# A change to a kernel

A Trainium2 kernel in raw Bass. Each change is traced through the code before it is run; then its result is given, and at the end why.

## The inputs

From the reference program:

~~~python
kernel_name = 'mk_vit_tower_d1_tok_img1024_r4_a1b711'
~~~

The reference program's inputs, by name, type and shape:

~~~text
x: float32 [16, 512, 256, 4]
L0_tok_weight: float32 [256, 4]
L0_tok_weighted_sum: float32 [256, 256]
L0_attn_wq: float32 [256, 1024]
L0_attn_wk: float32 [256, 1024]
L0_attn_wv: float32 [256, 1024]
L0_attn_wo: float32 [1024, 256]
L0_attn_proj: float32 [64, 64]
L0_attn_w1: float32 [256, 1024]
L0_attn_b1: float32 [1024]
L0_attn_w2: float32 [1024, 256]
L0_attn_b2: float32 [256]
L0_attn_g1: float32 [256]
L0_attn_beta1: float32 [256]
L0_attn_g2: float32 [256]
L0_attn_beta2: float32 [256]
L0_ffn_gate_w: float32 [9, 256]
L0_ffn_dyn_gate_w: float32 [8, 128, 256]
L0_ffn_dyn_up_w: float32 [8, 128, 256]
L0_ffn_dyn_down_w: float32 [8, 256, 128]
L0_ffn_sh_gate_w: float32 [1, 512, 256]
L0_ffn_sh_up_w: float32 [1, 512, 256]
L0_ffn_sh_down_w: float32 [1, 256, 512]
~~~

## The kernel

This version passes the check below. Parts that the changes do not touch are left out, as marked.

~~~python
import math
from contextlib import ExitStack
import concourse.bass as bass
from concourse import mybir
F32 = mybir.dt.float32
F16 = mybir.dt.float16
U32 = mybir.dt.uint32
ALU = mybir.AluOpType
ACT = mybir.ActivationFunctionType
AX = mybir.AxisListType
P = 128
T = 512
SEQS = 16
D = 256
DT = D // P
XK = 8
HEADS = 16
DH = 64
QT = HEADS * DH // P
VW = DH + 1
CH = 4
EPS = 1e-5
DEN_EPS = 1e-6
HALF = T // 2
XS = XK // 2
# ... lines 26 to 33 stand in the diff
TOK_SCALE = 256.0
V_SCALE = 64.0
WO_SCALE = 64.0
PHI_DOWN = 16.0
QK_SCALE = 1 / PHI_DOWN
def count(i, per, k):
    return i * per + k
def units(u, per, k):
    return count(u[0], 2 * per, u[1] * per + k)
def after(u, n):
    return u[0] + (u[1] + n) // 2, (u[1] + n) % 2
def some(value):
    return type(value) is not int or value > 0
def exp_ln_tables(nc, act):
    act.add_instruction(mybir.InstLoadActFuncSet(name=nc.get_next_instruction_name(), act_func_set_id=EXP_LN_SET))
def causal_mask(nc, gp, mask, made, n):
    gp.memset(mask, 1.0).then_inc(made, 1)
    gp.wait_ge(made, n + 1)
    gp.affine_select(out=mask, in_=mask, compare_op=ALU.is_ge, fill=0.0, base=0,
                     pattern=[[1, P]], channel_multiplier=-1).then_inc(made, 1)
def identity(nc, gp, ident, made, n):
    gp.memset(ident, 0.0).then_inc(made, 1)
    gp.wait_ge(made, n + 1)
    gp.affine_select(out=ident, in_=ident, compare_op=ALU.not_equal, fill=1.0, base=0,
                     pattern=[[-1, P]], channel_multiplier=1).then_inc(made, 1)
def attention_phase(nc, io):
    with ExitStack() as ctx:
        def sb(name, shape, dt=F32):
            return ctx.enter_context(nc.sbuf_tensor(name, [P, *shape], dt))
        def sem(name):
            return ctx.enter_context(nc.semaphore(name))
        tok_h, tok_l = sb("tok_h", [XK, D], F16), sb("tok_l", [XK, D], F16)
        qk_h, qk_l = sb("qk_h", [DT, 2 * QT * P], F16), sb("qk_l", [DT, 2 * QT * P], F16)
        wv_h, wv_l = sb("wv_h", [DT, HEADS * DH], F16), sb("wv_l", [DT, HEADS * DH], F16)
        wo_h, wo_l = sb("wo_h", [QT, D], F16), sb("wo_l", [QT, D], F16)
        ones = sb("ones", [P])
        ident = sb("ident", [P], F16)
        mask = sb("mask", [P])
        block_mask = sb("block_mask", [2, 2, VW])
        g1 = sb("g1", [DT])
        b1 = sb("b1", [DT])
        with ExitStack() as pre:
            def tmp(name, shape, dt=F32):
                return pre.enter_context(nc.sbuf_tensor(name, [P, *shape], dt))
            ws = tmp("ws", [DT, D])
            wd = tmp("wd", [4, D])
            tok_w = tmp("tok_w", [2, D])
            wqkT = tmp("wqkT", [2 * QT, D])
            proj2 = tmp("proj2", [P])
            qk_w = tmp("qk_w", [2, P])
            wv_w = tmp("wv_w", [DT, HEADS * DH])
            wo_w = tmp("wo_w", [QT, D])
            ps = [pre.enter_context(nc.psum_tensor(f"pre_ps{i}", [P, 512], F32)) for i in range(2)]
            loaded = pre.enter_context(nc.semaphore("w_loaded"))
            made = pre.enter_context(nc.semaphore("const_made"))
            zeroed = pre.enter_context(nc.semaphore("proj_zeroed"))
            tok_mul = pre.enter_context(nc.semaphore("tok_mul"))
            tok_hi = pre.enter_context(nc.semaphore("tok_hi"))
            tok_lo = pre.enter_context(nc.semaphore("tok_lo"))
            qk_mm = pre.enter_context(nc.semaphore("qk_mm"))
            qk_hi = pre.enter_context(nc.semaphore("qk_hi"))
# ... lines 95 to 97 left out
            with nc.Block() as block:
# ... lines 99 to 130 left out
                def _(act):
# ... lines 132 to 138 left out
                    nc.scalar.activation(wo_h[:, :, :], wo_w[:, :, :], ACT.Copy, scale=WO_SCALE).then_inc(vo_hi, 1)
# ... lines 140 to 145 left out
                def _(ve):
# ... lines 147 to 163 left out
                    nc.vector.scalar_tensor_tensor(wo_l[:, :, :], wo_w[:, :, :], WO_SCALE, wo_h[:, :, :],
# ... lines 165 to 171 left out
        xs = sb("xs", [XS, 2, HALF])
        xh, xl = sb("xh", [XS, 2, HALF], F16), sb("xl", [XS, 2, HALF], F16)
        hT = sb("hT", [DT, HALF])
        xc = sb("xc", [DT, HALF])
        sq = sb("sq", [DT, HALF])
        lnt = sb("lnt", [HALF])
        r0 = sb("r0", [HALF])
        r1 = sb("r1", [HALF])
        x0 = sb("x0", [DT, HALF])
        tn = sb("tn", [DT, HALF])
        nh, nl = sb("nh", [DT, T], F16), sb("nl", [DT, T], F16)
        ez, rz, fz = sb("ez", [2, 2, HALF]), sb("rz", [2, 2, HALF]), sb("fz", [2, 2, HALF])
# ... lines 184 to 192 left out
        on = sb("on", [2, 4, DH])
        oh, ol = sb("oh", [2, 4 * DH], F16), sb("ol", [2, 4 * DH], F16)
        ot = sb("ot", [2, QT, T], F16)
        at = sb("at", [DT, HALF])
        def bank(name, dt=F32):
            return ctx.enter_context(nc.psum_tensor(name, [P, 2048 // (4 if dt == F32 else 2)], dt))
        pM = bank("pM")
        pF = [bank("pF0"), bank("pF1")]
        pS = bank("pS")
        pO = [bank("pO0"), bank("pO1")]
        pT = bank("pT", F16)
        pKV = bank("pKV")
        x_loaded = [sem(f"x_loaded{i}") for i in range(XS)]
        xh_ready, xl_ready, tok_done = sem("xh_ready"), sem("xl_ready"), sem("tok_done")
        h_ready, mean_done, xc_ready, sq_ready, var_done = (
            sem("h_ready"), sem("mean_done"), sem("xc_ready"), sem("sq_ready"), sem("var_done"))
        rs_step = sem("rs_step")
        x0_ready, tn_ready, nh_ready, nl_ready = sem("x0_ready"), sem("tn_ready"), sem("nh_ready"), sem("nl_ready")
        h_stored, x0_stored = sem("h_stored"), sem("x0_stored")
        qk_done, e_ready, z_read, f_ready, fh_ready, fl_ready = (
            sem("qk_done"), sem("e_ready"), sem("z_read"), sem("f_ready"), sem("fh_ready"), sem("fl_ready"))
        v_done, vh_ready, vl_ready, v_ones = sem("v_done"), sem("vh_ready"), sem("vl_ready"), sem("v_ones")
        s_done, sm_ready, sh_ready, sl_ready = sem("s_done"), sem("sm_ready"), sem("sh_ready"), sem("sl_ready")
        o_done, dn_ready, rd_ready, on_ready, oh_ready, ol_ready = (
            sem("o_done"), sem("dn_ready"), sem("rd_ready"), sem("on_ready"), sem("oh_ready"), sem("ol_ready"))
        turned, turn_read = sem("turned"), sem("turn_read")
        kv_done, kvt_ready, kva_ready, kvh_ready, kvl_ready = (
            sem("kv_done"), sem("kvt_ready"), sem("kva_ready"), sem("kvh_ready"), sem("kvl_ready"))
        at_done, at_ready, at_stored = sem("at_done"), sem("at_ready"), sem("at_stored")
        NKV = 4 * (CH - 1)
        UNITS = 2 * SEQS
        def quad_heads(q):
            return [8 * (q // 2) + q % 2 + 2 * k for k in range(4)]
        def score_place(h):
            return 2 * (h // 8) + h % 2, (h % 8) // 2
        def key_turn(i, c, part):
            return count(i, TURNS, 6 * c + 2 * part + 1)
        def output_turn(i, c, g):
            return count(i, TURNS, 6 * c + (2, 4, 5, 6)[g] if c < CH - 1 else 6 * c + g + 1)
        def run(engine, steps):
            def step(name, *args):
                if name in steps:
                    steps[name](*args)
            def use(u, what, bank, before):
                kind, n = what
                if kind == "p":
                    step("project", after(u, -1), before)
                elif kind == "f":
                    step("features", after(u, 1), n, bank, before)
                else:
                    step("values", after(u, 1), n, bank, before)
            def finish(u, what, bank):
                if what[0] == "f":
                    step("phi", after(u, 1), what[1], bank)
                elif what[0] == "p":
                    step("project_read", after(u, -1))
            def norm(u, s):
                if s < XS:
                    step("mix", u, s)
                    if s < XS - 1:
# ... lines 253 to 274 stand in the diff
                return slots
            def unit(u, start=False, mix=True, last=False):
                i, h = u
                slots = dense(start, last)
                if mix:
# ... lines 280 to 333 stand in the diff
                step("scores_split", 0, 0, q)
            unit((0, 0), start=True)
            unit((0, 1))
            with engine.Fori(1, SEQS - 1) as i:
                unit((i, 0))
                unit((i, 1))
            unit((SEQS - 1, 0), mix=False)
            unit((SEQS - 1, 1), mix=False, last=True)
            step("turn", SEQS - 1, CH - 1, 2)
            step("turn", SEQS - 1, CH - 1, 3)
            step("project", (SEQS - 1, 1), ("p", 0, 1))
            step("project_read", (SEQS - 1, 1))
        block = ctx.enter_context(nc.Block())
        @block.sync
        def _(sp):
            def load(u, k):
                if some(units(u, XS, k + 1 - XS)):
                    sp.wait_ge(xh_ready, units(u, XS, k + 1 - XS))
                    sp.wait_ge(xl_ready, units(u, XS, k + 1 - XS))
                sp.dma_start(xs[:, k, :, :].rearrange("p a n -> p (a n)"),
                             io["x"].rearrange("(s h) k p n -> s h k p n", h=2)[u[0], u[1], k]).then_inc(x_loaded[k], 16)
            def rows(name, u):
                return io[name][u[0], :, :, u[1] * HALF:(u[1] + 1) * HALF].rearrange("t p n -> p t n")
            def store_rows(u):
                sp.wait_ge(h_ready, units(u, 1, 1))
                sp.dma_start(rows("h_dram", u), hT[:, :, :]).then_inc(h_stored, 16)
                sp.wait_ge(x0_ready, units(u, 1, 1))
                sp.dma_start(rows("x0_dram", u), x0[:, :, :]).then_inc(x0_stored, 16)
            def store_attention(u):
                sp.wait_ge(at_ready, units(u, 1, 1))
                sp.dma_start(rows("at_dram", u), at[:, :, :]).then_inc(at_stored, 16)
            def unit(u, start=False, load_more=True, mix=True):
                if load_more:
                    load(after(u, 3), 0)
                    load(after(u, 3), 1)
                if not start:
                    store_attention(after(u, -1))
                if load_more:
                    load(after(u, 3), 2)
                    load(after(u, 3), 3)
                if mix:
                    store_rows(after(u, 2))
            for u in ((0, 0), (0, 1)):
                for k in range(XS):
                    load(u, k)
            store_rows((0, 0))
            for k in range(XS):
                load((1, 0), k)
            store_rows((0, 1))
            unit((0, 0), start=True)
            unit((0, 1))
            with sp.Fori(1, SEQS - 2) as i:
                unit((i, 0))
                unit((i, 1))
            unit((SEQS - 2, 0))
            unit((SEQS - 2, 1), load_more=False)
            unit((SEQS - 1, 0), load_more=False, mix=False)
            unit((SEQS - 1, 1), load_more=False, mix=False)
            store_attention((SEQS - 1, 1))
            sp.wait_ge(h_stored, 16 * UNITS)
            sp.wait_ge(x0_stored, 16 * UNITS)
            sp.wait_ge(at_stored, 16 * UNITS)
        @block.tensor
        def _(pe):
            def three(out, wh, wl, mh, ml, first, last):
                pe.matmul(out, wh, mh, start=first, stop=False, skip_group_check=True)
                pe.matmul(out, wl, mh, start=False, stop=False, skip_group_check=True)
                return pe.matmul(out, wh, ml, start=False, stop=last, skip_group_check=True)
            def half(u):
                return slice(u[1] * HALF, (u[1] + 1) * HALF)
            def mix(u, k):
                if k == 0 and some(units(u, 5, -4)):
                    pe.wait_ge(rs_step, units(u, 5, -4))
                pe.wait_ge(xh_ready, units(u, XS, k + 1))
                pe.wait_ge(xl_ready, units(u, XS, k + 1))
                for t in range(2):
                    for m in range(DT):
                        cols = slice(m * P, (m + 1) * P)
                        mm = three(pM[:, m * HALF:(m + 1) * HALF], tok_h[:, 2 * k + t, cols], tok_l[:, 2 * k + t, cols],
                                   xh[:, k, t, :], xl[:, k, t, :], k == t == m == 0, k == XS - 1 and t == 1)
                mm.then_inc(tok_done, 1)
            def mean(u):
                pe.wait_ge(h_ready, units(u, 1, 1))
                for t in range(DT):
                    mm = pe.matmul(pM[:, 0:HALF], ones[:, :], hT[:, t, :], start=(t == 0), stop=(t == DT - 1))
                mm.then_inc(mean_done, 1)
            def var(u):
                pe.wait_ge(sq_ready, units(u, 1, 1))
                for t in range(DT):
                    mm = pe.matmul(pM[:, 0:HALF], ones[:, :], sq[:, t, :], start=(t == 0), stop=(t == DT - 1))
                mm.then_inc(var_done, 1)
            def bank_free(w, before):
                kind, n, back = before
                if kind == "f" and some(units(w, FEATS, n + 1 - FEATS * back)):
                    pe.wait_ge(f_ready, units(w, FEATS, n + 1 - FEATS * back))
                elif kind == "v" and some(units(w, VALS, n + 1 - VALS * back)):
                    pe.wait_ge(vl_ready, units(w, VALS, n + 1 - VALS * back))
                elif kind == "p":
                    pe.wait_ge(at_ready, units(w, 1, -1))
            def features(w, n, bank_no, before):
                if n == 0:
                    pe.wait_ge(nh_ready, units(w, DT, DT))
                    pe.wait_ge(nl_ready, units(w, DT, DT))
                bank_free(w, before)
                for b in range(2):
                    j = 2 * FEAT_ORDER[n] + b
                    cols = slice(j * P, (j + 1) * P)
                    for t in range(DT):
                        mm = three(pF[bank_no][:, b * HALF:(b + 1) * HALF], qk_h[:, t, cols], qk_l[:, t, cols],
                                   nh[:, t, half(w)], nl[:, t, half(w)], b == t == 0, t == DT - 1)
                mm.then_inc(qk_done, 1)
            def values(w, n, bank_no, before):
                bank_free(w, before)
                c = 2 * w[1] + n // 2
                toks, cols = slice(c * P, (c + 1) * P), slice(n % 2 * T, (n % 2 + 1) * T)
                for t in range(DT):
                    mm = three(pF[bank_no][:, :], nh[:, t, toks], nl[:, t, toks], wv_h[:, t, cols], wv_l[:, t, cols],
                               t == 0, t == DT - 1)
                mm.then_inc(v_done, 1)
            def project(u, before):
                bank_free(after(u, 2 - before[2] * (before[0] == "p")), before)
                pe.wait_ge(turn_read, output_turn(u[0], 2 * u[1] + 1, 3))
# ... lines 456 to 462 stand in the diff
                toks = slice(c * P, (c + 1) * P)
                pe.wait_ge(fl_ready, units((i, c // 2), FEATS, 4 if q < 2 else FEATS))
                n = 4 * c + q
                if some(count(i, 16, n)):
                    pe.wait_ge(sm_ready, count(i, 16, n))
                for k, h in enumerate(quad_heads(q)):
                    rows = slice(DH * (h % 2), DH * (h % 2) + DH)
                    key, qry = QT + h // 2, h // 2
                    mm = three(pS[:, k * P:(k + 1) * P], qkh[rows, key, toks], qkl[rows, key, toks],
                               qkh[rows, qry, toks], qkl[rows, qry, toks], k == 0, True)
                mm.then_inc(s_done, 1)
            def keys(i, c, part):
                toks = slice(c * P, (c + 1) * P)
                if part == 1:
                    pe.wait_ge(fl_ready, units((i, c // 2), FEATS, FEATS))
                if some(key_turn(i, c, part) - 1):
                    pe.wait_ge(turn_read, key_turn(i, c, part) - 1)
                for half_no, src in enumerate((qkh, qkl)):
                    for p in range(4):
                        w = 4 * half_no + p
                        mm = pe.transpose(pT[:, w * P:(w + 1) * P], src[:, QT + 4 * part + p, toks], ident[:, :])
                mm.then_inc(turned, 1)
            def outputs(i, c, g):
                n = 4 * c + g
                toks = slice(c * P, (c + 1) * P)
                out = pO[g % 2]
                if some(count(i, 16, n - 1)):
                    pe.wait_ge(on_ready, count(i, 16, n - 1))
                first = True
                if c > 0:
                    pe.wait_ge(kvh_ready, count(i, NKV, 4 * (c - 1) + g + 1))
                    pe.wait_ge(kvl_ready, count(i, NKV, 4 * (c - 1) + g + 1))
                    for k in range(2):
                        p = 2 * g + k
                        mm = three(out[:, 2 * VW * k:2 * VW * (k + 1)], qkh[:, p, toks], qkl[:, p, toks],
                                   kvh[:, p, :, :], kvl[:, p, :, :], first, True)
                        first = False
                if g % 2 == 0:
                    pe.wait_ge(sh_ready, count(i, 16, 4 * c + g + 2))
                    pe.wait_ge(sl_ready, count(i, 16, 4 * c + g + 2))
                if g == 0:
                    if type(i) is int and i == 0 and c == 0:
                        pe.wait_ge(v_ones, 2)
                    pe.wait_ge(vh_ready, count(i, 2 * VALS, 2 * c + 2))
                    pe.wait_ge(vl_ready, count(i, 2 * VALS, 2 * c + 2))
                for k in range(4):
                    h = 4 * g + k
                    q, w = score_place(h)
                    mm = three(out[:, VW * k:VW * (k + 1)], sh[:, q, w, :], sl[:, q, w, :],
                               vh[:, c, h, :], vl[:, c, h, :], first, True)
                    first = False
                mm.then_inc(o_done, 1)
            def sums(i, c, g):
                u = 4 * c + g
                pe.wait_ge(turn_read, key_turn(i, c, g // 2))
                if some(count(i, NKV, u)):
                    pe.wait_ge(kvt_ready, count(i, NKV, u))
                for k in range(2):
                    p = 2 * g + k
                    mm = three(pKV[:, 2 * VW * k:2 * VW * (k + 1)], kt[:, 0, p, :], kt[:, 1, p, :],
                               vh[:, c, 2 * p:2 * p + 2, :], vl[:, c, 2 * p:2 * p + 2, :], k == 0, True)
                mm.then_inc(kv_done, 1)
            def turn(i, c, g):
# ... lines 526 to 530 left out
                for part, src in enumerate((oh, ol)):
# ... lines 532 to 535 left out
            run(pe, dict(mix=mix, mean=mean, var=var, features=features, values=values, scores=scores, keys=keys,
                         outputs=outputs, sums=sums, turn=turn, project=project))
        @block.scalar
        def _(act):
# ... lines 540 to 555 left out
            def rstd(u):
# ... lines 557 to 559 left out
                nc.scalar.activation(lnt[:, :], pM[:, 0:HALF], ACT.Ln, bias=EPS).then_inc(rs_step, 1)
# ... lines 561 to 568 left out
            def normed(u):
                if some(units(u, VALS, -VALS)):
                    act.wait_ge(v_done, units(u, VALS, -VALS))
                for m in range(DT):
                    act.wait_ge(tn_ready, units(u, DT, m + 1))
                    nc.scalar.activation(nh[:, m, u[1] * HALF:(u[1] + 1) * HALF], tn[:, m, :], ACT.Identity,
                                         bias=b1[:, m:m + 1]).then_inc(nh_ready, 1)
            def features(w, n, bank_no, before):
# ... lines 577 to 580 left out
                nc.scalar.activation(rz[:, s, :, :], pF[bank_no][:, :].rearrange("p (b n) -> p b n", b=2), ACT.Relu,
# ... lines 582 to 587 left out
            def values(w, n, bank_no, before):
                c, eight = 2 * w[1] + n // 2, n % 2
                act.wait_ge(v_done, units(w, VALS, n + 1))
                nc.scalar.activation(vh[:, c, 8 * eight:8 * eight + 8, 0:DH],
                                     pF[bank_no][:, :].rearrange("p (h e) -> p h e", e=DH), ACT.Copy,
# ... lines 593 to 607 left out
            def outputs_split(i, c, g):
# ... lines 609 to 612 left out
                elif c > 0:
# ... lines 614 to 619 left out
                                     ACT.Copy).then_inc(oh_ready, 1)
            def sums_split(i, c, g):
                u = 4 * c + g
                act.wait_ge(kva_ready, count(i, NKV, u + 1))
                act.wait_ge(o_done, count(i, 16, u + 1))
                nc.scalar.activation(kvh[:, 2 * g:2 * g + 2, :, :], kvacc[:, 2 * g:2 * g + 2, :, :],
                                     ACT.Copy).then_inc(kvh_ready, 1)
            run(act, dict(split=split, h=h, centre=centre, rstd=rstd, normed=normed, features=features, values=values,
                          scores_split=scores_split, turn=turn, outputs_split=outputs_split,
                          sums_split=sums_split))
        @block.vector
        def _(ve):
            def centre(u):
                ve.wait_ge(mean_done, units(u, 1, 1))
                if some(units(u, 1, 0)):
                    ve.wait_ge(sq_ready, units(u, 1, 0))
                    ve.wait_ge(x0_ready, units(u, 1, 0))
                nc.vector.tensor_tensor(xc[:, :, :], hT[:, :, :],
                                        pM[:, 0:HALF].unsqueeze(1).broadcast_to([P, DT, HALF]),
                                        ALU.subtract).then_inc(xc_ready, 1)
            def x0_rows(u):
                ve.wait_ge(rs_step, units(u, 5, 2))
                ve.wait_ge(xc_ready, units(u, 1, 1))
                if some(units(u, 1, 0)):
                    ve.wait_ge(x0_stored, units(u, 16, 0))
                    ve.wait_ge(tn_ready, units(u, DT, 0))
                nc.vector.tensor_tensor(x0[:, :, :], xc[:, :, :], r0[:, :].unsqueeze(1).broadcast_to([P, DT, HALF]),
                                        ALU.mult).then_inc(x0_ready, 1)
            def normed(u):
                ve.wait_ge(rs_step, units(u, 5, 5))
                ve.wait_ge(x0_ready, units(u, 1, 1))
                if some(units(u, DT, 0)):
                    ve.wait_ge(nh_ready, units(u, DT, 0))
                    ve.wait_ge(nl_ready, units(u, DT, 0))
                for m in range(DT):
                    nc.vector.scalar_tensor_tensor(tn[:, m, :], x0[:, m, :], g1[:, m:m + 1], r1[:, :],
                                                   ALU.mult, ALU.mult).then_inc(tn_ready, 1)
                for m in range(DT):
                    cols = slice(u[1] * HALF, (u[1] + 1) * HALF)
                    ve.wait_ge(tn_ready, units(u, DT, m + 1))
                    ve.wait_ge(nh_ready, units(u, DT, m + 1))
                    nc.vector.scalar_tensor_tensor(nl[:, m, cols], tn[:, m, :], b1[:, m:m + 1], nh[:, m, cols],
                                                   ALU.add, ALU.subtract).then_inc(nl_ready, 1)
            def phi(w, n, bank_no):
                s = n % 2
                pair = 2 * FEAT_ORDER[n]
                ve.wait_ge(e_ready, units(w, FEATS, n + 1))
                if some(units(w, FEATS, n - 1)):
                    ve.wait_ge(fl_ready, units(w, FEATS, n - 1))
                nc.vector.scalar_tensor_tensor(fz[:, s, :, :], pF[bank_no][:, :].rearrange("p (b n) -> p b n", b=2), 0.0,
                                               ez[:, s, :, :], ALU.max, ALU.add).then_inc(f_ready, 1)
                ve.wait_ge(f_ready, units(w, FEATS, n + 1))
                nc.vector.tensor_copy(qkh[:, pair:pair + 2, w[1] * HALF:(w[1] + 1) * HALF],
                                      fz[:, s, :, :]).then_inc(fh_ready, 1)
            def values(w, n, bank_no, before):
                c, heads = 2 * w[1] + n // 2, slice(n % 2 * 8, n % 2 * 8 + 8)
                ve.wait_ge(vh_ready, units(w, VALS, n + 1))
                nc.vector.scalar_tensor_tensor(vl[:, c, heads, 0:DH], pF[bank_no][:, :].rearrange("p (h e) -> p h e", e=DH),
                                               1 / V_SCALE, vh[:, c, heads, 0:DH],
                                               ALU.mult, ALU.subtract).then_inc(vl_ready, 1)
            def project_read(u):
# ... lines 681 to 687 stand in the diff
                ve.wait_ge(s_done, count(i, 16, n + 1))
                if some(count(i, 16, n - 1)):
                    ve.wait_ge(sh_ready, count(i, 16, n - 1))
                    ve.wait_ge(sl_ready, count(i, 16, n - 1))
                nc.vector.tensor_tensor(sm[:, n % 2, :, :], pS[:, :].rearrange("p (a b) -> p a b", b=P),
                                        mask[:, :].unsqueeze(1).broadcast_to([P, 4, P]),
                                        ALU.mult).then_inc(sm_ready, 1)
            def keys(i, c, part):
                ve.wait_ge(turned, key_turn(i, c, part))
                if some(count(i, NKV, 4 * c - 2 + 2 * part)):
                    ve.wait_ge(kv_done, count(i, NKV, 4 * c - 2 + 2 * part))
                nc.vector.tensor_copy(kt[:, :, 4 * part:4 * part + 4, :],
                                      pT[:, :].rearrange("p (a f n) -> p a f n", a=2, f=4)).then_inc(turn_read, 1)
            def outputs(i, c, g):
                n = 4 * c + g
                s = n % 2
                heads = pO[g % 2][:, 0:4 * VW].rearrange("p (h e) -> p h e", e=VW)
                ve.wait_ge(o_done, count(i, 16, n + 1))
                nc.vector.tensor_scalar(dn[:, s, :], heads[:, :, DH], DEN_EPS / PHI_DOWN ** 2, None,
                                        ALU.add).then_inc(dn_ready, 1)
                ve.wait_ge(dn_ready, count(i, 16, n + 1))
                nc.vector.reciprocal(rd[:, s, :], dn[:, s, :]).then_inc(rd_ready, 1)
                ve.wait_ge(rd_ready, count(i, 16, n + 1))
                if some(count(i, 16, n - 1)):
                    ve.wait_ge(oh_ready, count(i, 16, n - 1))
                    ve.wait_ge(ol_ready, count(i, 16, n - 1))
                nc.vector.tensor_tensor(on[:, s, :, :], heads[:, :, 0:DH],
                                        rd[:, s, :].unsqueeze(2).broadcast_to([P, 4, DH]),
                                        ALU.mult).then_inc(on_ready, 1)
            def sums(i, c, g):
                u = 4 * c + g
                ve.wait_ge(kv_done, count(i, NKV, u + 1))
                pairs = slice(2 * g, 2 * g + 2)
                found = pKV[:, 0:4 * VW].rearrange("p (a b e) -> p a b e", a=2, b=2)
                if c == 0:
                    if some(count(i, NKV, 0)):
                        ve.wait_ge(kvh_ready, count(i, NKV, 0))
                        ve.wait_ge(kvl_ready, count(i, NKV, 0))
                    nc.vector.tensor_tensor(kvt[:, :, :, :], found, block_mask[:, :, :, :],
                                            ALU.mult).then_inc(kvt_ready, 1)
                    ve.wait_ge(kvt_ready, count(i, NKV, u + 1))
                    nc.vector.tensor_copy(kvacc[:, pairs, :, :], kvt[:, :, :, :]).then_inc(kva_ready, 1)
                else:
                    ve.wait_ge(kva_ready, count(i, NKV, u))
                    nc.vector.tensor_tensor(kvt[:, :, :, :], found, block_mask[:, :, :, :],
                                            ALU.mult).then_inc(kvt_ready, 1)
                    ve.wait_ge(kvt_ready, count(i, NKV, u + 1))
                    ve.wait_ge(kvh_ready, count(i, NKV, u - 3))
                    ve.wait_ge(kvl_ready, count(i, NKV, u - 3))
                    nc.vector.tensor_tensor(kvacc[:, pairs, :, :], kvacc[:, pairs, :, :], kvt[:, :, :, :],
                                            ALU.add).then_inc(kva_ready, 1)
            run(ve, dict(centre=centre, x0=x0_rows, normed=normed, phi=phi, values=values, project_read=project_read,
                         scores=scores, keys=keys, outputs=outputs, sums=sums))
        @block.gpsimd
        def _(gp):
            gp.memset(vh[:, :, :, DH:VW], 1.0).then_inc(v_ones, 1)
            gp.memset(vl[:, :, :, DH:VW], 0.0).then_inc(v_ones, 1)
            def split(u, k):
                gp.wait_ge(xh_ready, units(u, XS, k + 1))
                if some(units(u, XS, k + 1 - XS)):
                    gp.wait_ge(tok_done, units(u, XS, k + 1 - XS))
                nc.gpsimd.tensor_tensor(xl[:, k, :, :], xs[:, k, :, :], xh[:, k, :, :], ALU.subtract).then_inc(xl_ready, 1)
            def phi(w, n, bank_no):
                pair = 2 * FEAT_ORDER[n]
                cols = slice(w[1] * HALF, (w[1] + 1) * HALF)
                gp.wait_ge(fh_ready, units(w, FEATS, n + 1))
                nc.gpsimd.tensor_tensor(qkl[:, pair:pair + 2, cols], fz[:, n % 2, :, :], qkh[:, pair:pair + 2, cols],
# ... lines 755 to 765 left out
            def sums_split(i, c, g):
# ... lines 767 to 771 left out
            run(gp, dict(split=split, phi=phi, scores_split=scores_split, outputs_split=outputs_split,
                         sums_split=sums_split))
# ... lines 774 to 787 left out
def mlp_phase(nc, io):
    with ExitStack() as ctx:
# ... lines 790 to 814 left out
        with ExitStack() as pre:
# ... lines 816 to 828 left out
            with nc.Block() as block:
# ... lines 830 to 865 left out
                def _(ve):
# ... lines 867 to 877 left out
                    for n, (w, h, l, scale) in enumerate(splits):
# ... lines 879 to 932 left out
        def run(engine, s):
            def body(i, before, after):
                s["w1"](i, before, (0, 1))
                if after:
                    s["mean2"](i + 1)
                s["w1"](i, before, range(2, FT))
                if after:
# ... lines 940 to 946 left out
                if after:
                    s["var2"](i + 1)
                if after:
                    s["scale2"](i + 1)
                if before:
                    s["gate_up"](i - 1, after, (0,))
                s["mean3"](i, before)
                if after:
                    s["shift2"](i + 1)
                if before:
                    s["gate_up"](i - 1, after, (1, 2))
                s["var3"](i)
                if before:
                    s["gate_up"](i - 1, after, (3,))
# ... lines 961 to 981 left out
        def at_start(i):
            return type(i) is int and i == 0
# ... lines 984 to 1023 left out
        def _(pe):
            def three(out, wh, wl, mh, ml, first, last):
                pe.matmul(out, wh, mh, start=first, stop=False, skip_group_check=True)
                pe.matmul(out, wl, mh, start=False, stop=False, skip_group_check=True)
                return pe.matmul(out, wh, ml, start=False, stop=last, skip_group_check=True)
            def mean2(i):
                pe.wait_ge(x1_ready, count(i, DT, DT))
                if not (type(i) is int and i < 2):
# ... lines 1032 to 1035 left out
            def var2(i):
                if not (type(i) is int and i < 2):
# ... lines 1038 to 1042 left out
            def w1(i, before, js):
# ... lines 1044 to 1046 left out
                for j in js:
                    if j >= 2:
                        pe.wait_ge(gz_ready, count(i, FT, j - 1))
                    elif not (type(i) is int and i < 2):
                        pe.wait_ge(az_ready, count(i, ST, -ST))
                    cols = slice(j * P, (j + 1) * P)
                    for t in range(DT):
                        mm = three(pW[j % 2][:, :], w1_h[:, t, cols], w1_l[:, t, cols], n2h[:, t, :], n2l[:, t, :],
                                   t == 0, t == DT - 1)
                    mm.then_inc(w1_done, 1)
            def w2(i, js):
                if js[0] == 0 and not (type(i) is int and i < 2):
                    pe.wait_ge(ob_ready, count(i, CH, -CH))
                for j in js:
                    pe.wait_ge(gh_ready, count(i, FT, j + 1))
                    pe.wait_ge(gl_odd if j % 2 else gl_even, count(i, FT // 2, j // 2 + 1))
                    for m in range(DT):
                        cols = slice(m * P, (m + 1) * P)
                        mm = three(pY[m][:, :], w2_h[:, j, cols], w2_l[:, j, cols], gh[:, j, :], gl[:, j, :],
# ... lines 1066 to 1075 left out
            def gate_up(i, after, js):
                for j in js:
# ... lines 1078 to 1080 left out
                    elif j == 0 and after is not None:
                        pe.wait_ge(gz_ready, count(i + 1, FT, FT))
                    elif j == 0:
                        pe.wait_ge(gz_ready, FT * SEQS)
                    elif after:
# ... lines 1086 to 1090 left out
                    for out, base in ((g, 0), (u, ST * P)):
                        cols = slice(base + j * P, base + (j + 1) * P)
                        for t in range(DT):
                            mm = three(out[:, :], sg_h[:, t, cols], sg_l[:, t, cols], xnh[:, t, :], xnl[:, t, :],
# ... lines 1095 to 1102 left out
            def down(i):
                pe.wait_ge(hp_ready, DT * SEQS if type(i) is int and i == SEQS - 1 else count(i + 1, DT, DT))
                for k in range(ST):
                    pe.wait_ge(ah_ready, count(i, ST, k + 1))
                    pe.wait_ge(al_ready, count(i, ST, k + 1))
                    for c in range(CH):
                        toks = slice(c * P, (c + 1) * P)
                        mm = three(pY[c % 2][:, c // 2 * D:(c // 2 + 1) * D], ah[:, k, toks], al[:, k, toks],
                                   sd_h[:, k, :], sd_l[:, k, :], k == 0 and c < 2, k == ST - 1)
                mm.then_inc(down_done, 1)
            def logits(i):
# ... lines 1114 to 1117 left out
                for c in range(CH):
                    toks = slice(c * P, (c + 1) * P)
                    for t in range(DT):
                        mm = three(pL[:, c * n:(c + 1) * n], xnh[:, t, toks], xnl[:, t, toks], gw_h[:, t, :],
                                   gw_l[:, t, :], c == 0 and t == 0, t == DT - 1)
                mm.then_inc(lg_done, 1)
            def turn_rows(i, before):
                pe.wait_ge(xnh_ready, count(i, DT, DT))
                pe.wait_ge(xnl_ready, count(i, DT, DT))
                for half in range(2):
# ... lines 1128 to 1134 left out
                    for c in range(2):
                        toks = slice((2 * half + c) * P, (2 * half + c + 1) * P)
                        for part, src in enumerate((xnh, xnl)):
# ... lines 1138 to 1171 left out
        def _(act):
# ... lines 1173 to 1183 left out
            def var2(i):
                act.wait_ge(var2_done, count(i, 1, 1))
                if type(i) is int and i < 2:
# ... lines 1187 to 1210 left out
            def gate_up(i, after, js):
# ... lines 1212 to 1258 left out
        def _(ve):
# ... lines 1260 to 1306 left out
            def gate_up(i, after, js):
# ... lines 1308 to 1453 left out
            def mask(i):
                routing(i, EXP1_AFTER + (0 if type(i) is int and i == SEQS - 1 else 2 * FT), MASK_AFTER)
# ... lines 1456 to 1462 left out
        def _(gp):
# ... lines 1464 to 1472 left out
            def w1(i, before, js):
                for j in (j for j in js if j % 2 == 0):
                    gp.wait_ge(gh_ready, count(i, FT, j + 1))
                    nc.gpsimd.tensor_tensor(gl[:, j, :], gz[:, j % 4, :], gh[:, j, :], ALU.subtract).then_inc(gl_even, 1)
                    if before and not (type(i) is int and i < 2):
                        send(i - 2, *((1, (2,)), (1, (3,)), (2, (0,)), (2, (1,)))[j // 2])
            def sums(i):
# ... lines 1480 to 1485 left out
            def gate_up(i, after, js):
# ... lines 1487 to 1489 left out
            def rstd3(i):
# ... lines 1491 to 1493 left out
                if not (type(i) is int and i >= SEQS - 2):
# ... lines 1495 to 1506 left out
            def mean3(i, before):
                if type(i) is int and i == SEQS - 1:
                    return
                sums(i + 1)
            def var2(i):
                if at_start(i):
                    sums(0)
            def counts(i):
                pass
            def down(i):
                send(i, 0, range(TOP))
                send(i, 1, (0, 1))
                if type(i) is int and i >= SEQS - 2:
# ... lines 1520 to 1522 left out
            def w2(i, js):
                if js[0] > 0 and not (type(i) is int and i < 2):
                    send(i - 2, 2, (2, 3))
                    send(i - 2, 3, range(TOP))
            def mean2(i):
                if type(i) is int and i < 2:
# ... lines 1529 to 1538 left out
WCOLS = 2 * DT * P + D
# ... lines 1540 to 1543 left out
def routed_phase(nc, io):
    with ExitStack() as ctx:
# ... lines 1546 to 1576 left out
        def at_start(i):
            return type(i) is int and i == 0
# ... lines 1579 to 1614 left out
        def _(pe):
            def three(out, wh_, wl_, mh, ml, first, last):
                pe.matmul(out, wh_, mh, start=first, stop=False, skip_group_check=True)
                pe.matmul(out, wl_, mh, start=False, stop=False, skip_group_check=True)
                return pe.matmul(out, wh_, ml, start=False, stop=last, skip_group_check=True)
            def turn(i, g):
# ... lines 1621 to 1623 left out
                for b in range(2):
                    slot = (2 * g + b) % RING
                    pe.wait_ge(gathered[slot], count(i, 32, 16 * ((2 * g + b) // RING + 1)))
                    for w in range(2 * DT):
                        at = w * 2 * P + b * P
                        mm = pe.transpose(out[:, at:at + P], xg[:, slot, w * P:(w + 1) * P], ident[:, :])
                mm.then_inc(t_done, 1)
            def gate_up(i, g):
# ... lines 1632 to 1638 left out
                for half in range(2):
                    for t in range(DT):
                        at = (half * DT + t) * P
                        mm = three(pG[g % 2][:, half * 2 * P:(half + 1) * 2 * P], wh[:, e, at:at + P], wl[:, e, at:at + P],
                                   xf[:, g % 2, t, :], xf[:, g % 2, DT + t, :], half == 0 and t == 0, t == DT - 1)
                mm.then_inc(gu_done, 1)
            def down(i, g):
# ... lines 1646 to 1650 left out
                cols = slice(2 * DT * P, WCOLS)
                for b in range(2):
                    toks = slice(b * P, (b + 1) * P)
                    mm = three(pD[g % 2][:, b * D:(b + 1) * D], ah[:, g % 2, toks], al[:, g % 2, toks],
                               wh[:, e, cols], wl[:, e, cols], b == 0, True)
# ... lines 1656 to 1745 left out
        def _(gp):
# ... lines 1747 to 1767 left out
            def body(i, more):
                for g in range(PG):
                    for b in range(2):
# ... lines 1771 to 1773 left out
                        elif more:
# ... lines 1775 to 1787 left out
def kernel(**inputs):
# ... lines 1789 to 1799 left out
    x = np.transpose(np.reshape(a["x"], (2 * SEQS, HALF, DT, P, 4)), (0, 4, 3, 2, 1))
    arrays = {
        "x": plain(x).reshape(2 * SEQS, XS, P, DT * HALF),
# ... lines 1803 to 1826 left out
    for name, v in arrays.items():
        launch[f"in_{name}"] = v
        io[name] = nc.dram_tensor(f"in_{name}", list(v.shape), mybir.dt.from_np(v.dtype), kind="ExternalInput").ap()
    io["out"] = nc.dram_tensor("out_rows", [TOKENS + DUMMIES, D], F32, kind="ExternalOutput").ap()
    for name in ("h_dram", "x0_dram", "at_dram"):
        io[name] = nc.dram_tensor(name, [SEQS, DT, P, T], F32, kind="Internal").ap()
    io["xrow_dram"] = nc.dram_tensor("xrow_dram", [TOKENS + DUMMIES, 2 * D], F16, kind="Internal").ap()
    io["list_dram"] = nc.dram_tensor("list_dram", [EXPERTS * SLOTS, 2], U32, kind="Internal").ap()
# ... lines 1835 to 1837 left out
~~~

## The check

Each version is built for the chip and then run in the instruction-level simulator with its race detector on. The run must end, and the outputs must be finite and agree with the reference within bounds. A version can fail by a data race, a semaphore race, a deadlock, NaN or inf, wrong values, a read of memory that it has not written, or a refusal by the build. The simulator fills memory that was never written with NaN and refuses most reads of bytes that still belong to an earlier tile. The race detector takes semaphore waits and drains, with what follows from them, as order. Queue order serves between TensorE's matmuls and transposes, except in the row-tile case below; on another engine it does not order a compute instruction's write after an earlier compute instruction's read, whatever the distance. It also counts as data races, when nothing orders them, two engines on one PSUM bank and 32-partition quadrant, reads included; two matmuls from different row tiles of one tiling mode into one bank and quadrant; and two Pool instructions in which different Q7 cores both read or both write the same 16 partitions, the cores being counted from each operand's start partition. A wait on an engine's compute instruction covers its earlier compute instructions. Most reads of SBUF or PSUM bytes last written under another tensor's name are refused, padding included.

## Change 1, to the kernel above

~~~diff
--- before.py
+++ after.py
@@ -26,8 +26,9 @@
 FEATS = 8
 VALS = 4
 FEAT_ORDER = (0, 4, 1, 5, 2, 6, 3, 7)
-DENSE = ((("f", 0), ("f", 1)), (("f", 2),), (("p", 0),), (("v", 0), ("f", 3)), (("f", 4), ("v", 1)),
-         (("f", 5), ("v", 2)), (("f", 6), ("f", 7)), (("v", 3),))
+DENSE = ((("f", 0),), (("f", 1), ("p", 0)), (("f", 2), ("v", 0)), (("f", 3), ("f", 4)), (("v", 1), ("f", 5)),
+         (("v", 2), ("f", 6)), (("f", 7),), (("v", 3),))
+OUT_BANK = 0
 TURNS = 6 * CH - 2
 EXP_LN_SET = 6
 EXP_LN_SET = 6
@@ -253,22 +254,24 @@
                         step("split", u, s + 1)
                     else:
                         step("h", u)
-                elif s == 4:
+                elif s == 5:
+                    step("x0", u)
+            def norm_early(u, s):
+                if s == 4:
                     step("mean", u)
                     step("centre", u)
                 elif s == 5:
                     step("var", u)
                     step("rstd", u)
                 elif s == 6:
-                    step("x0", u)
                     step("normed", u)
             def dense(first, last):
                 slots, before, n = [], {0: ("v", VALS - 1, 1), 1: ("f", FEATS - 1, 1)}, 0
                 for s in range(8):
-                    uses = []
-                    for kind, k in DENSE[s]:
+                    uses = [], []
+                    for place, (kind, k) in enumerate(DENSE[s]):
                         if not ((kind == "p" and first) or (kind != "p" and last)):
-                            uses.append(((kind, k), n % 2, before[n % 2]))
+                            uses[place].append(((kind, k), n % 2, before[n % 2]))
                             before[n % 2] = (kind, k, 0)
                         n += 1
                     slots.append(uses)
@@ -280,54 +283,55 @@
                     step("split", after(u, 2), 0)
                 for s in range(8):
                     c, g = 2 * h + s // 4, s % 4
-                    uses = slots[s]
+                    early, late = slots[s]
+                    summed = (c, g - 2) if g >= 2 and c < CH - 1 else (c - 1, g + 2) if g < 2 and c > 0 else None
                     if g < 2:
                         quad = (i, c, g + 2)
                     elif c < CH - 1:
                         quad = (i, c + 1, g - 2)
                     else:
                         quad = None if last else (i + 1, 0, g - 2)
-                    if uses:
-                        use(u, *uses[0])
+                    for what in early:
+                        use(u, *what)
+                    if mix:
+                        norm_early(after(u, 2), s)
                     if g >= 2:
                         step("turn", i, c, g - 2)
                     elif c > 0:
                         step("turn", i, c - 1, g + 2)
                     elif not start:
                         step("turn", i - 1, CH - 1, g + 2)
-                    if g == 0 and c > 0:
-                        step("sums", i, c - 1, 3)
                     step("outputs", i, c, g)
-                    if g in (1, 2) and c < CH - 1:
-                        step("keys", i, c, g - 1)
-                    if uses:
-                        finish(u, *uses[0][:2])
+                    for what in early:
+                        finish(u, *what[:2])
                     if quad is not None:
                         step("scores", *quad)
                     step("outputs_split", i, c, g)
-                    if len(uses) > 1:
-                        use(u, *uses[1])
-                    if g > 0 and c < CH - 1:
-                        step("sums", i, c, g - 1)
+                    for what in late:
+                        use(u, *what)
+                    if summed is not None:
+                        step("sums", i, *summed)
+                    if g in (1, 2) and c < CH - 1:
+                        step("keys", i, c, g - 1)
                     if quad is not None:
                         step("scores_split", *quad)
-                    if g > 0 and c < CH - 1:
-                        step("sums_split", i, c, g - 1)
-                    if g == 0 and c > 0:
-                        step("sums_split", i, c - 1, 3)
+                    if summed is not None:
+                        step("sums_split", i, *summed)
                     if mix:
                         norm(after(u, 2), s)
-                    if len(uses) > 1:
-                        finish(u, *uses[1][:2])
+                    for what in late:
+                        finish(u, *what[:2])
             step("split", (0, 0), 0)
             for s in range(8):
+                norm_early((0, 0), s)
                 norm((0, 0), s)
             step("split", (0, 1), 0)
             slots = dense(True, False)
             for s in range(8):
-                for what, bank_no, before in slots[s]:
+                for what, bank_no, before in slots[s][0] + slots[s][1]:
                     use((0, -1), what, bank_no, before)
                     finish((0, -1), what, bank_no)
+                norm_early((0, 1), s)
                 norm((0, 1), s)
             for q in range(2):
                 step("scores", 0, 0, q)
@@ -456,7 +460,7 @@
                 for m in range(DT):
                     cols = slice(m * P, (m + 1) * P)
                     for t in range(QT):
-                        mm = three(pF[1][:, m * HALF:(m + 1) * HALF], wo_h[:, t, cols], wo_l[:, t, cols],
+                        mm = three(pF[OUT_BANK][:, m * HALF:(m + 1) * HALF], wo_h[:, t, cols], wo_l[:, t, cols],
                                    ot[:, 0, t, half(u)], ot[:, 1, t, half(u)], m == t == 0, t == QT - 1)
                 mm.then_inc(at_done, 1)
             def scores(i, c, q):
@@ -681,7 +685,7 @@
                 ve.wait_ge(at_done, units(u, 1, 1))
                 if some(units(u, 1, 0)):
                     ve.wait_ge(at_stored, units(u, 16, 0))
-                nc.vector.tensor_scalar(at[:, :, :], pF[1][:, :].rearrange("p (m n) -> p m n", m=DT), 1 / WO_SCALE, None,
+                nc.vector.tensor_scalar(at[:, :, :], pF[OUT_BANK][:, :].rearrange("p (m n) -> p m n", m=DT), 1 / WO_SCALE, None,
                                         ALU.mult).then_inc(at_ready, 1)
             def scores(i, c, q):
                 n = 4 * c + q
~~~

### Trace

1. The hunks, in order.
   - DENSE: new slot table. OUT_BANK = 0 is a new name.
   - `norm`: x0 moves from slot 6 to the end of slot 5.
   - `norm_early`: new, takes mean/centre (slot 4), var/rstd (slot 5) and normed (slot 6). They touch pM, xc, sq, r0, r1 and tn.
   - `dense`: each slot now returns an (early, late) pair.
   - `unit`: early uses, then norm_early, turn, outputs, early finish, scores, late uses, sums, keys, late finish. The sums run one slot later (kt, pKV, kvt, kvacc, kvh).
   - Prologue: calls norm_early and concatenates the two lists.
   - `project` and `project_read`: bank pF[1] becomes pF[OUT_BANK].

2. Bank parity. Numbering the new table gives f0=0, f1=1, p0=2, f2=3, v0=4, f3=5, f4=6, v1=7, f5=8, v2=9, f6=10, f7=11, v3=12. Bank is `n % 2`: bank 0 holds f0, p0, v0, f4, f5, f6, v3, and bank 1 holds f1, f2, f3, v1, v2, f7. p0 is in bank 0, as OUT_BANK says. The seeds `0: ("v", VALS - 1, 1), 1: ("f", FEATS - 1, 1)` match the last users v3 and f7. `n += 1` runs for skipped uses too, so parity holds in the first and last units.

3. Does each bank reuse wait for the right reader? Take unit U, with w = U+1.
   - p0 follows f0. `after(u, 2 - ...)` on u = U-1 gives U+1, so the wait is f_ready >= 8(U+1)+1, the phi of f0. That phi waited e_ready, so the ScalarE side is included.
   - v0 follows p0: at_ready >= (U+1)-1 = U, and project_read of U-1 is the U-th increment.
   - Bank 0 then runs f4 after v0 (vl_ready), f5 after f4, f6 after f5, v3 after f6. Each awaited step finished in an earlier slot.
   - Last unit: p0 sees v3 with back 1, so w = (16,0) and vl_ready >= 128 = 32*4.
   - Final project: before = ("p",0,1), w = (16,0), at_ready >= 31, met by the read of (15,0).
   - Unit (0,0) skips p, so v0 sees f0 directly.

4. Can project wait for something issued after it? It needs `output_turn(u[0], 2 * u[1] + 1, 3)`. In unit U that turn is issued at slot 1, by `turn(i, c-1, 3)` or `turn(i-1, CH-1, 3)`, before the late uses. project is now late in slot 1, so TensorE has already issued the transpose, and ScalarE's turn copy is ahead of anything that depends on project. No cycle appears.

5. Transpose numbering. Keys moved later inside the slot. Slot g=1: turn(c-1,3), keys(c,0). Slot g=2: turn(c,0), keys(c,1). Slot g=3: turn(c,1). The required sequence 6c+1 key, 6c+2 out0, 6c+3 key, 6c+4, 6c+5, 6c+6 survives. Each `keys` waits for turn_read one below its own number, so the increments from VectorE and ScalarE stay chained; the body of PE `turn` is left out.

6. Delayed sums. `summed` gives (c,0) at g=2, (c,1) at g=3, (c,2) at the next g=0 and (c,3) at the next g=1, for c = 0..2: twelve in order, equal to NKV. c=3 with g>=2 gives None.
   - kt: keys(c,0) waits kv_done >= 4c-2; sums (c-1,1) ran at g=3 of chunk c-1. keys(c,1) waits 4c; sums(c-1,3) ran at g=1 of chunk c. Both awaited sums precede.
   - outputs(c,g) waits for kvh 4(c-1)+g+1. The tightest cases are (c,2), whose sum ran at g=0, and (c,3), at g=1; both lead by two slots.
   - kvh overwrite: sums_split waits `o_done, count(i, 16, u + 1)`, the output that read the old sums, now two slots earlier.

7. Is vh overwritten while a later sum still reads it? sums(1,2) and (1,3) now run in unit (i,1), slots 0 and 1, reading vh[:, 1]. That unit's values write chunk 0 with v0, v1 and chunk 1 with v2, v3. v2 is at slot 5; ScalarE waits v_done, incremented by a later matmul on the same TensorE queue, whose matmuls complete in program order by the Trainium skill's TensorE page. vl then follows vh_ready.

8. kvt on VectorE for c == 0. kvt of u=1 overwrites what the kvacc copy of u=0 reads, and that branch has no kva_ready wait. Queue order does not serve here, so a covering wait or an explicit drain is needed.
   - u=0 at slot 2: ScalarE sums_split waits kva_ready(0).
   - Slot 3 early: ScalarE runs features f3 after it, and VectorE phi f3 waits e_ready before sums(0,1). Ordered.
   - u=1 to u=2, slot 4: VectorE values v1 waits vh_ready, issued after sums_split(0,1).
   - u=2 to u=3, slot 5: v2 does the same.
   - u=4 onward waits `kva_ready, count(i, NKV, u)`. u=0 of the next sequence waits kvh_ready for all earlier sums.
   - c=0 lies only in h=0 units, never in the `last` one, so f3, v1 and v2 always exist.

9. Norm chain. h is at slot 3's end; mean at slot 4 waits h_ready. centre waits mean_done; var at slot 5 waits sq_ready, which follows xc_ready, so pM is read before TensorE rewrites it. rstd waits are mostly left out; the printed Ln feeds rs_step. x0 at slot 5's end waits rs_step 5u+2 from rstd earlier in that slot, plus x0_stored and tn_ready of the previous unit. mix of the next unit waits rs_step 5u-4, the Ln read of pM. normed writes nh after v_done of 4(U+1) for unit U+2, and those values ran in unit U-1.

10. Feature supply. scores for chunk 2, q = 0, 1 come at slots 6 and 7 and need fl_ready 4, that is f0..f3, finished by slot 3. q = 2, 3 come in the next unit and need all 8; f7 finishes in slot 6. phi writes the half of qkh that unit U-1 read; those reads precede the features on TensorE, and qk_done carries that order through e_ready. For fz, phi waits fl_ready n-1 from Pool; f3 and f4 share slot 3 with f3 finished first.

11. Stores. project_read at slot 1 waits at_stored of U-2, issued by the sync engine in unit U-1. Its loads wait only for splits of earlier slots. Prologue: units at (0,-1) map to w = (0,0), and the back counts are 0, so no wait is made. norm_early precedes norm in each slot, so var and rstd come before x0.

12. No new operand shape or engine appears: pF[0] has pF[1]'s shape and dtype. Weighing: no printed line leaves an access unordered or a wait pointing forward. The riskiest new access is the kvt overwrite in the c == 0 branch, closed by `ve.wait_ge(e_ready, units(w, FEATS, n + 1))` in phi f3 and `ve.wait_ge(vh_ready, units(w, VALS, n + 1))` in v1 and v2. The remaining doubt is in the omitted ScalarE and Pool lines. The forecast is a pass.

Verdict before the run: it passes the check (chance of passing: 88 in 100).

### Result

The version passed the check.

## Why change 1 passed

A near version deadlocked:

~~~text
DeadlockException: Deadlock detected!
simulate(): machine quiescent with 54 timeline(s) still parked — deadlock:
  core 0 I-4283: parked on SemWait { wait: SyncWait { sync_type: semaphore, id: 151, ant_name: Some("turn_read"), wait_mode: sem_ge_imm, wait_value: Some(342), wait_reg: None }, receive_overhead_ns: 29 }
  core 0 I-4300: parked on Devi
~~~

From that version to this one (the hunks that bear on the fault; 2 others are left out):

~~~diff
--- before.py
+++ after.py
@@ -269,8 +269,8 @@
                 slots, before, n = [], {0: ("v", VALS - 1, 1), 1: ("f", FEATS - 1, 1)}, 0
                 for s in range(8):
-                    uses = []
-                    for kind, k in DENSE[s]:
+                    uses = [], []
+                    for place, (kind, k) in enumerate(DENSE[s]):
                         if not ((kind == "p" and first) or (kind != "p" and last)):
-                            uses.append(((kind, k), n % 2, before[n % 2]))
+                            uses[place].append(((kind, k), n % 2, before[n % 2]))
                             before[n % 2] = (kind, k, 0)
                         n += 1
@@ -284,5 +284,5 @@
                 for s in range(8):
                     c, g = 2 * h + s // 4, s % 4
-                    uses = slots[s]
+                    early, late = slots[s]
                     summed = (c, g - 2) if g >= 2 and c < CH - 1 else (c - 1, g + 2) if g < 2 and c > 0 else None
                     if g < 2:
@@ -292,6 +292,6 @@
                     else:
                         quad = None if last else (i + 1, 0, g - 2)
-                    if uses:
-                        use(u, *uses[0])
+                    for what in early:
+                        use(u, *what)
                     if mix:
                         norm_early(after(u, 2), s)
@@ -303,11 +303,11 @@
                         step("turn", i - 1, CH - 1, g + 2)
                     step("outputs", i, c, g)
-                    if uses:
-                        finish(u, *uses[0][:2])
+                    for what in early:
+                        finish(u, *what[:2])
                     if quad is not None:
                         step("scores", *quad)
                     step("outputs_split", i, c, g)
-                    if len(uses) > 1:
-                        use(u, *uses[1])
+                    for what in late:
+                        use(u, *what)
                     if summed is not None:
                         step("sums", i, *summed)
~~~

In slot 1 DENSE holds `("f", 1), ("p", 0)`. The last unit, (15,1), drops every use that is not "p", so there p0 stands alone. What keeps the order is `uses[place].append(((kind, k), n % 2, before[n % 2]))`: p0 keeps place 1 and is issued from `for what in late:`, after that slot's `step("turn", i, c - 1, g + 2)`.

`project` for (15,0) waits `turn_read` for `output_turn(u[0], 2 * u[1] + 1, 3)`. With TURNS = 22 that is 15*22 + 6*1 + 6 = 342, the wait value in the message. Turn 342 is turn(15, 1, 3), made at c = 2, g = 1: slot 1 of the same unit.

The near version packed the uses into one list. With f1 gone, p0 became `uses[0]` and went out early. The parked instruction is likely TensorE's wait in `project`: it stands ahead of the transpose that leads to increment 342, so the stream never reaches that transpose. In all other units that run p0, f1 is present and p0 was `uses[1]`, so only the last one stuck.

The rule comes from the code: an engine's stream stops at a wait, and the step that feeds it must not stand behind it on that stream.

On a chip. No chip run of this version is shown, and a pass in the simulator leaves that open.

The trace in hindsight. The forecast was right. Step 4 decided it: project late in slot 1, behind the turn it needs. It gave the general unit and did not test the last one, where f1 is dropped and only the fixed place keeps p0 late; that is the near version's fault, so the real risk was closed only in part. Step 3 visited the last unit, but only for the bank wait, whose 128 and the final 31 recount correctly.

Recounting found one slip, without consequence: step 6 calls (c,2) and (c,3) the tightest cases, but all four outputs of a chunk come two slots after the sums they wait for. The kvt route of step 8 holds through f3, v1 and v2 in slots 3, 4 and 5. Steps 5 and 9 rested partly on left-out ScalarE and PE lines; the pass settles those doubts for the simulator only.

To carry over. When a schedule table gives a use a place relative to a step it waits on, run the first and last units, where entries are dropped, and check that the remaining use keeps its place. Compute its wait value and find the step that supplies that count on the same engine's stream.
